# State-space layer followed by a top-two mixture-of-experts feed-forward network

A Trainium2 kernel in raw Bass, and a series of changes to it. Each change is traced through the code, then its result is given.

The kernel places its SBUF and PSUM buffers by hand and orders the queues of SP, Pool, DVE, ACT and PE with semaphores. After the state-space layer, its gated linear unit and a normalisation, DVE's `route` picks two experts per token for each of two halves, with logits and counts from PE in `bank[6]` and `bank[7]` and exponentials from ACT. Pool scatters the rows of `hx` (128 values, an id and a gate) into `xs_dram`, grouped by expert. SP reloads them in blocks of 128 rows through the 12 rows of `xs`, at places read from `btab`, while PE, ACT and DVE run each block through its expert's two matrices. `finish_block` scales each block by its gates and raises `yb_ready`, which releases Pool's scatter of the result and SP's refill of the `xs` row.

## The inputs

The reference program's inputs, by name, type and shape:

~~~text
L0_attn_x: float32 [2, 2048, 128]
L0_attn_in_W: float32 [128, 128]
L0_attn_in_b: float32 [128]
L0_attn_log_dt: float32 [128]
L0_attn_C: float32 [128, 32, 2]
L0_attn_log_A_real: float32 [128, 32]
L0_attn_A_imag: float32 [128, 32]
L0_attn_D_skip: float32 [128]
L0_attn_glu_W: float32 [256, 128]
L0_attn_glu_b: float32 [256]
L0_attn_out_W: float32 [128, 128]
L0_attn_out_b: float32 [128]
L0_ffn_router_w: float32 [128, 14]
L0_ffn_rms_w: float32 [14, 128]
L0_ffn_w1: float32 [14, 128, 256]
L0_ffn_w2: float32 [14, 256, 128]
L0_ffn_rms_w_s: float32 [2, 128]
L0_ffn_w1_s: float32 [2, 128, 256]
L0_ffn_w2_s: float32 [2, 256, 128]
~~~

## The kernel

This version passes the check below. Parts that the changes do not touch are left out, as marked.

~~~python
from contextlib import ExitStack
import numpy as np
import concourse.bass as bass
from concourse import mybir
F32 = mybir.dt.float32
U32 = mybir.dt.uint32
ALU = mybir.AluOpType
ACT = mybir.ActivationFunctionType
AX = mybir.AxisListType
P = 128
LN_EPS = 1e-5
RMS_EPS = 1.1920929e-07
PI = float(np.pi)
MAGIC = 12582912.0
LOG2E = float(np.log2(np.e))
LN2_HI = 0.693359375
LN2_LO = float(np.log(2.0) - 0.693359375)
TWO_PI = 6.2831850
FACT = [1.0, 1.0, 2.0, 6.0, 24.0, 120.0, 720.0, 5040.0, 40320.0, 362880.0]
def build_kernel(nc, x, in_w, in_b, log_dt, c_par, log_a, a_imag, d_skip, glu_w, glu_b,
                 out_w, out_b, router_w, rms_w, w1, w2, rms_ws, w1s, w2s, out):
    B, L, D = x.shape
    N = a_imag.shape[1]
    NT = B * L // P
    NC = L // P
    NPAIR = D // 2
    NG, HG = 4, D // 4
    PG = HG // 2
    NX = D // 4
    E, ES, HID = w1.shape[0], w1s.shape[0], w1.shape[2]
    EA, HC = E + ES, HID // P
    TOKENS = B * L
    ROUTES = 2 * TOKENS
    STEP = 6
    NBLK = -(-(ROUTES // P + E - 1) // STEP) * STEP
    UNROLL = 2 * STEP
    LOOPS = (NBLK - STEP) // UNROLL
    LOADS = NBLK - STEP + UNROLL
    RB = TOKENS // P + 1
    NULL = E * RB
    NROW = (NULL + 1) * P
    NB, BT = 2, NT // 2
    BE = BT * E
    ROW = D + 2
    NOWHERE = 1 << 20
    CH = NT // 4
    HALF = NC // 2
    assert (NBLK - STEP) % UNROLL == 0 and (B, L, D, N) == (2, 2048, 128, 32) and (E, ES, HID) == (14, 2, 256)
    ctx = ExitStack()
    with ctx:
        def sb(name, shape, dt=F32):
            return ctx.enter_context(nc.sbuf_tensor(name, shape, dt))
        def sem(name):
            return ctx.enter_context(nc.semaphore(name))
        bank = [ctx.enter_context(nc.psum_tensor(f"bank{i}", [P, 512], F32)) for i in range(8)]
# ... lines 56 to 128 left out
        ksb = sb("ksb", [HG, NG, 256])
        stats = sb("stats", [P, NT, 6])
        mv = sb("mv", [P, NT, 2])
        ve = sb("ve", [P, NT])
        vars2 = sb("vars2", [P, CH, 2, 4])
        root0 = sb("root0", [P, CH, 2, 4])
        roott = sb("roott", [P, CH, 2, 4])
        roots = sb("roots", [P, CH, 2, 4])
        rs0 = sb("rs0", [P, NT])
        rs1 = sb("rs1", [P, NT])
        rstd = sb("rstd", [P, NT])
        nmr = sb("nmr", [P, NT])
        upper = sb("upper", [P, P])
        ones = sb("ones", [P, P])
        rank_w = sb("rank_w", [P, 448])
        first = sb("first", [P, BE])
        region = sb("region", [P, E])
        blk = sb("blk", [P, LOADS])
        xinit = sb("xinit", [P, ROW])
        rw = sb("rw", [P, E])
        rmsn = sb("rmsn", [EA, P])
        rmsT = sb("rmsT", [P, EA])
        ybi = sb("ybi", [P, STEP])
        col = [sb(f"col{i}", [P, NT]) for i in range(8)]
        e14 = [sb(f"e14_{i}", [P, E]) for i in range(4)]
        m12 = sb("m12", [P, NT, 2])
        pos = sb("pos", [P, 2, NT], U32)
        etab = sb("etab", [P, NBLK + STEP], U32)
        btab = sb("btab", [P, LOADS], U32)
        ptab = sb("ptab", [P, E], U32)
        xs_dram = nc.dram_tensor("xs_dram", [NROW, ROW], F32, kind="Internal")
        y_dram = nc.dram_tensor("y_dram", [ROUTES, D], F32, kind="Internal")
        ab_dram = nc.dram_tensor("ab_dram", [D, 2 * N], F32, kind="Internal")
        kp_dram = nc.dram_tensor("kp_dram", [D, 256], F32, kind="Internal")
        par_in = sem("par_in")
        x_in = [sem(f"x_in{g}") for g in range(4)]
        w_in = sem("w_in")
        b_in = sem("b_in")
        const_ready = sem("const_ready")
        pool_step = sem("pool_step")
        dve_step = sem("dve_step")
        act_step = sem("act_step")
        ab_ready = sem("ab_ready")
        ab_out = sem("ab_out")
        abb_in = [sem(f"abb_in{g}") for g in range(NG)]
        abb_used = sem("abb_used")
        turns_ready = sem("turns_ready")
        psin_ready = sem("psin_ready")
        em_ready = sem("em_ready")
        var_ready = sem("var_ready")
        rs_ready = sem("rs_ready")
        btab_ready = sem("btab_ready")
        m12_zero = sem("m12_zero")
        pads_out = sem("pads_out")
        xn_ready = sem("xn_ready")
        scaled = sem("scaled")
        xn_act = sem("xn_act")
        wT_ps = sem("wT_ps")
        wT_ready = sem("wT_ready")
        xnT_ps = sem("xnT_ps")
        xnT_ready = sem("xnT_ready")
        u_ps = sem("u_ps")
        u_ready = sem("u_ready")
        r0_ready = sem("r0_ready")
        mag_ready = sem("mag_ready")
# ... lines 194 to 238 left out
        scale_ready = sem("scale_ready")
        h0_ready = sem("h0_ready")
        ids_ready = sem("ids_ready")
        hx_ready = sem("hx_ready")
        hT_ps = sem("hT_ps")
        hT_ready = sem("hT_ready")
        r_ps = sem("r_ps")
        rstd_ready = sem("rstd_ready")
        lg_ready = sem("lg_ready")
        ex_ready = sem("ex_ready")
        m_ready = sem("m_ready")
        rank_ps = sem("rank_ps")
        pos_ready = sem("pos_ready")
        sh_ps = sem("sh_ps")
        sh_ready = sem("sh_ready")
        so_ps = sem("so_ps")
        so_added = sem("so_added")
        rows_out = sem("rows_out")
        xs_in = [sem(f"xs_in{z}") for z in range(UNROLL)]
        pool_turn = sem("pool_turn")
        xt_ps = sem("xt_ps")
        xt_ready = sem("xt_ready")
        wc_ready = sem("wc_ready")
        hid_ps = sem("hid_ps")
        act_ready = sem("act_ready")
        yb_ps = sem("yb_ps")
        yb_ready = sem("yb_ready")
        yb_out = [sem(f"yb_out{z}") for z in range(STEP)]
        y_in = [sem(f"y_in{g}") for g in range(4)]
# ... lines 268 to 270 left out
        def table_product(engine, g, r):
            return engine.tensor_tensor(v1[:, g * HG:(g + 1) * HG, r], mag[:, g].rearrange("p (h n) -> p h n", h=HG),
                                        trig[:, g % 2, r].rearrange("p (h n) -> p h n", h=HG), ALU.mult)
        def weigh_states(engine, link, b, lo, hi):
            c = slice(NC * b + lo, NC * b + hi)
            shape = [P, 2, NX, hi - lo]
            engine.tensor_tensor(mul1[:, :, :, c], lw[:, 1:3, :].unsqueeze(3).broadcast_to(shape), st[:, :, :, c], ALU.mult)
            link(engine.tensor_tensor(mul2[:, :, :, c], lw[:, 5, :].unsqueeze(1).unsqueeze(3).broadcast_to(shape),
                                      st[:, ::-1, :, c], ALU.mult))
            return engine.tensor_tensor(mul1[:, :, :, c], mul1[:, :, :, c], mul2[:, :, :, c], ALU.add)
        def state_copy(k, r, b, lo, hi):
            m, e = k // 2, k % 2
            return (s_bd[64 * e + 32 * r:64 * e + 32 * r + 32, m::2, e, NC * b + lo + 1:NC * b + hi + 1],
                    mul1[32 * k:32 * k + 32, r, :, NC * b + lo:NC * b + hi])
        def y_tiles(i):
            return y_sb[:, :, 16 * i:16 * i + 16].rearrange("p c (x k) -> p c x k", k=4)
        block = ctx.enter_context(nc.Block())
        @block.sync
        def _(sp):
# ... lines 290 to 298 left out
            for g in range(NG):
                src = bass.AP(ab_dram, g * HG * 2 * N, [[0, P], [1, HG * 2 * N]])
                sp.dma_start(abb[g].rearrange("p h c -> p (h c)"), src).then_inc(abb_in[g], 16)
            for g in range(NG):
# ... lines 303 to 312 left out
                if g == 3:
                    sp.wait_ge(r0_ready, 4)
                    sp.wait_ge(xnT_ps, 8)
                src = bass.AP(kp_dram, g * HG * 256, [[1, P], [256, HG], [1, P]])
                sp.dma_start(hank[g], src).then_inc(hank_in[g], 16)
            sp.wait_ge(xinit_ready, 1)
            sp.dma_start(xs_dram.ap()[NULL * P:NROW, :], xinit[:]).then_inc(pads_out, 16)
            sp.wait_ge(btab_ready, 1)
            for e in range(E):
                r = sp.value_load(ptab[0:1, e:e + 1], min_val=0, max_val=(NULL - 1) * P)
                sp.dma_start(xs_dram.ap()[bass.ds(r, P), :], xinit[:]).then_inc(pads_out, 16)
            sp.wait_ge(pads_out, 16 * (E + 1))
            xs_rows = xs_dram.ap().rearrange("(b p) c -> p b c", p=P)
            def load_rows(n, z0, routed=None):
                _, places = nc.values_load_multi_w_load_instructions(
                    btab[0:1, bass.ds(n, 4)], engines=[mybir.EngineType.SP], min_val=0, max_val=NULL)
                if routed is not None:
                    sp.wait_ge(rows_out, routed)
                for z, r in enumerate(places, z0):
                    sp.dma_start(xs[:, z, :], xs_rows[:, bass.ds(r, 1), :]
                                 .rearrange("p b c -> p (b c)")).then_inc(xs_in[z], 16)
            for z in range(0, UNROLL, 4):
                load_rows(z, z, 16 * 2 * NT if z == 0 else None)
            with sp.Fori(0, LOOPS) as it:
                for z in range(0, UNROLL, 4):
                    sp.wait_ge(yb_ready, it * UNROLL + (z + 4 + 2))
                    load_rows(it * UNROLL + (UNROLL + z), z)
            y_tok = y_dram.ap().rearrange("(i p k) d -> p i (k d)", p=P, k=2)
            for z in range(STEP):
                sp.wait_ge(yb_out[z], 16 * (NBLK // STEP))
            for g in range(4):
                rows = slice(8 * g, 8 * g + 8)
                sp.dma_start(yl[:, rows], y_tok[:, rows]).then_inc(y_in[g], 16)
            out_tok = out.rearrange("b (c p) d -> p (b c) d", p=P)
            for g in range(4):
                rows = slice(8 * g, 8 * g + 8)
                sp.wait_ge(sum_ready, g + 1)
                sp.dma_start(out_tok[:, rows], x_sb[:, rows]).then_inc(out_done, 16)
            for z in range(UNROLL):
                sp.wait_ge(xs_in[z], 16 * (LOADS // UNROLL))
            sp.wait_ge(out_done, 64)
        @block.gpsimd
        def _(pool):
            g_ = nc.gpsimd
            steps = [0]
            def link(ins):
                steps[0] += 1
                ins.then_inc(pool_step, 1)
                pool.wait_ge(pool_step, steps[0])
            link(g_.memset(ident[:], 0.0))
            link(g_.affine_select(out=ident[:], in_=ident[:], compare_op=ALU.not_equal, fill=1.0,
# ... lines 364 to 375 left out
            def power(g):
                pool.wait_ge(var_ready, g + 1)
                g_.tensor_tensor(rs0[:, 8 * g:8 * g + 8], ve[:, 8 * g:8 * g + 8], mhalf[:, 8 * g:8 * g + 8],
                                 ALU.pow).then_inc(rs_ready, 1)
            tt, ts = g_.tensor_tensor, g_.tensor_scalar
            pool.wait_ge(em_ready, 1)
            pool.wait_ge(psin_ready, 1)
            tS, cb, lr, li, er, gr, gi, tmp = t
            ar, ai = e33[:, 1:N + 1], aim[:]
# ... lines 385 to 395 left out
            link(tt(tmp[:], er[:], ar, ALU.mult))
            link(tt(gr[:], gr[:], tmp[:], ALU.subtract))
            tt(gi[:], li[:], ar, ALU.mult)
            link(tt(tmp[:], er[:], ai, ALU.mult))
# ... lines 400 to 406 left out
            tt(er[:], er[:], tS[:], ALU.add)
            link(tt(cb[:], cb[:], tmp[:], ALU.subtract))
            ts(q2[:, 0, :], er[:], 2.0, None, ALU.mult)
            link(ts(q2[:, 1, :], cb[:], -2.0, None, ALU.mult))
            tt(er[:], q2[:, 0, :], lr[:], ALU.mult)
            tt(tS[:], q2[:, 1, :], li[:], ALU.mult)
            tt(cb[:], q2[:, 0, :], li[:], ALU.mult)
            link(tt(tmp[:], q2[:, 1, :], lr[:], ALU.mult))
            tt(q1[:, 2, :], er[:], tS[:], ALU.add)
            tt(q1[:, 3, :], cb[:], tmp[:], ALU.subtract)
            tt(q1[:, 0, :], mag128[:], cs128[:], ALU.mult)
            link(tt(q1[:, 1, :], mag128[:], sn[:, 1, :], ALU.mult))
            g_.engine_nop().then_inc(q_ready, 1)
            power(0)
            for g in range(NG):
                pool.wait_ge(mag_ready, g + 1)
                pool.wait_ge(trig_ready, g + 1)
                table_product(g_, g, 1).then_inc(v1_pool, 1)
            power(1)
            power(2)
            power(3)
            link(g_.memset(ones[:], 1.0))
            link(g_.affine_select(out=upper[:], in_=ones[:], compare_op=ALU.is_gt, fill=0.0,
                                  base=0, pattern=[[1, P]], channel_multiplier=-1))
            g_.iota(rank_w[:], pattern=[[0, NT], [-1, E]], base=E, channel_multiplier=0,
                    allow_small_or_imprecise_dtypes=True)
            g_.iota(region[:], pattern=[[RB * P, E]], base=0, channel_multiplier=0,
                    allow_small_or_imprecise_dtypes=True)
            g_.iota(blk[:], pattern=[[1, LOADS]], base=0, channel_multiplier=0,
                    allow_small_or_imprecise_dtypes=True)
            g_.memset(m12[:], 0.0).then_inc(m12_zero, 1)
            link(g_.memset(first[:], 1.0))
            link(g_.memset(first[:].rearrange("p (e i) -> p e i", e=E)[:, :, 0:1], 0.0))
            for g in range(4):
                rows = slice(8 * g, 8 * g + 8)
                pool.wait_ge(*((xn_ready, g + 1) if g < 3 else (xn_act, 1)))
                link(g_.tensor_tensor(x_sb[:, rows], x_sb[:, rows], xn[:, rows], ALU.add))
                g_.tensor_tensor(x_sb[:, rows], x_sb[:, rows], outb_bc[:].unsqueeze(1).broadcast_to([P, 8, D]),
                                 ALU.add).then_inc(r0_ready, 1)
            pool.wait_ge(v1_dve, NG)
            pool.wait_ge(v1_pool, NG)
            g_.memset(area[:, 8192:12288], 0.0).then_inc(sbd_zero, 1)
            pool.wait_ge(scan_half, 1)
            for b in range(B):
                weigh_states(g_, link, b, 0, HALF).then_inc(mul_pool, 1)
            pool.wait_ge(yq_ps, 8)
            ids = hx[:, :, :, D:D + 1].bitcast(U32).rearrange("p i k o -> p i (k o)")
            g_.iota(ids, pattern=[[2 * P, NT], [1, 2]], base=0, channel_multiplier=2).then_inc(ids_ready, 1)
            for c in range(CH):
                pool.wait_ge(q2_ready, c + 1)
                src, r0, tmp = vars2[:, c], root0[:, c], roott[:, c]
                link(tt(r0, src, mhalf[:, 0:8].rearrange("p (a i) -> p a i", a=2), ALU.pow))
                link(tt(tmp, r0, r0, ALU.mult))
                link(tt(tmp, tmp, src, ALU.mult))
                link(ts(tmp, tmp, -0.5, 1.5, ALU.mult, ALU.add))
                link(tt(roots[:, c], r0, tmp, ALU.mult))
                g_.engine_nop().then_inc(scale_ready, 1)
                k = slice(4 * c, 4 * c + 4)
                link(tt(rstd[:, k], roots[:, c, 0], roots[:, c, 1], ALU.mult))
                tt(rstd[:, k], rstd[:, k], vars2[:, c, 0], ALU.mult).then_inc(rstd_ready, 1)
            pool.wait_ge(ids_ready, 1)
            for b in range(NB):
                pool.wait_ge(hx_ready, CH // NB * (b + 1))
                pool.wait_ge(pos_ready, b + 1)
                for i in range(BT * b, BT * b + BT):
                    for k in range(2):
                        pool.indirect_dma_start(out=xs_dram.ap(), out_offset=bass.IndirectOffsetOnAxis(ap=pos[:, k, i:i + 1], axis=0),
                                                in_=hx[:, i, k, :], in_offset=None, bounds_check=NROW - 1,
                                                oob_is_err=False).then_inc(rows_out, 16)
            last_row = pool.to_reg(ROUTES - 1)
            def send_block(z):
                pool.indirect_dma_start(out=y_dram.ap(), out_offset=bass.IndirectOffsetOnAxis(ap=ybi[:, z:z + 1].bitcast(U32), axis=0),
                                        in_=yb[:, z, :], in_offset=None, bounds_check=last_row,
                                        oob_is_err=False).then_inc(yb_out[z], 16)
            for z in range(STEP):
                pool.wait_ge(yb_ready, z + 1 + 2)
                send_block(z)
            with pool.Fori(0, LOOPS) as it:
                for z in range(UNROLL):
                    pool.wait_ge(yb_ready, it * UNROLL + (STEP + z + 1 + 2))
                    g_.sem_inc(pool_turn, 1)
                    send_block(z % STEP)
        @block.vector
        def _(dve):
            v = nc.vector
            steps = [0]
            def link(ins):
                steps[0] += 1
                ins.then_inc(dve_step, 1)
                dve.wait_ge(dve_step, steps[0])
            dve.wait_ge(par_in, 64)
            link(v.tensor_scalar(p33[:], p33[:], -87.0, 88.0, ALU.max, ALU.min))
            link(v.tensor_scalar(z33[:], p33[:], LOG2E, MAGIC + 127.0, ALU.mult, ALU.add))
            link(v.tensor_scalar(q33[:], z33[:], -(MAGIC + 127.0), None, ALU.add))
            link(v.scalar_tensor_tensor(out=r33[:], in0=q33[:], scalar=-LN2_HI, in1=p33[:], op0=ALU.mult, op1=ALU.add))
            link(v.scalar_tensor_tensor(out=r33[:], in0=q33[:], scalar=-LN2_LO, in1=r33[:], op0=ALU.mult, op1=ALU.add))
            link(v.tensor_scalar(q33[:], r33[:], 1.0 / FACT[7], None, ALU.mult))
            for k in (6, 5, 4, 3, 2, 1):
                link(v.scalar_tensor_tensor(out=q33[:], in0=q33[:], scalar=1.0 / FACT[k], in1=r33[:],
                                            op0=ALU.add, op1=ALU.mult))
            link(v.tensor_scalar(z33[:].bitcast(U32), z33[:].bitcast(U32), 23, None, ALU.logical_shift_left))
            link(v.scalar_tensor_tensor(out=e33[:], in0=q33[:], scalar=1.0, in1=z33[:], op0=ALU.add, op1=ALU.mult))
            v.tensor_scalar(ab[:, 0, :], e33[:, 1:N + 1], e33[:, 0:1], -1.0, ALU.mult, ALU.mult)
# ... lines 510 to 515 left out
            link(v.tensor_tensor(fr[:], fr[:], frq[:], ALU.subtract))
            v.tensor_scalar(frq[:].bitcast(U32), fr[:].bitcast(U32), 0x7FFFFFFF, None, ALU.bitwise_and).then_inc(turns_ready, 1)
            link(v.tensor_scalar(ey[:], ab[:, 0, :], -24.0, 1.0 / 32, ALU.max, ALU.mult))
            link(v.tensor_scalar(em[:], ey[:], 1.0 / FACT[9], None, ALU.mult))
# ... lines 520 to 526 left out
            link(v.tensor_tensor(den[:], den[:], inv[:], ALU.add))
            v.reciprocal(inv[:], den[:]).then_inc(em_ready, 1)
            def ln_stats(g):
                dve.wait_ge(x_in[g], 16)
                for i in range(8 * g, 8 * g + 8):
                    last = v.bn_stats(stats[:, i, :], x_sb[:, i, :])
                link(last)
                for i in range(8 * g, 8 * g + 8):
                    last = v.bn_aggr(mv[:, i, :], stats[:, i, :])
                link(last)
                v.tensor_scalar(ve[:, 8 * g:8 * g + 8], mv[:, 8 * g:8 * g + 8, 1], LN_EPS, None,
                                ALU.add).then_inc(var_ready, 1)
            def ln_scale(g):
                c = slice(8 * g, 8 * g + 8)
                dve.wait_ge(rs_ready, g + 1)
                link(v.tensor_tensor(rs1[:, c], rs0[:, c], rs0[:, c], ALU.mult))
                link(v.tensor_tensor(rs1[:, c], rs1[:, c], ve[:, c], ALU.mult))
                link(v.tensor_scalar(rs1[:, c], rs1[:, c], -0.5, 1.5, ALU.mult, ALU.add))
                link(v.tensor_tensor(rstd[:, c], rs1[:, c], rs0[:, c], ALU.mult))
                if g == 3:
                    v.scalar_tensor_tensor(out=nmr[:, c], in0=mv[:, c, 0], scalar=-1.0, in1=rstd[:, c],
                                           op0=ALU.mult, op1=ALU.mult).then_inc(scaled, 1)
            def ln_norm(g):
                ln_scale(g)
                for i in range(8 * g, 8 * g + 8):
                    last = v.tensor_scalar(xn[:, i, :], x_sb[:, i, :], mv[:, i, 0:1], rstd[:, i:i + 1],
                                           ALU.subtract, ALU.mult)
                last.then_inc(xn_ready, 1)
# ... lines 555 to 570 left out
            def evict_u(i):
                dve.wait_ge(u_ps, i + 1)
                src = bank[2 + i % 2][:].rearrange("p (c h) -> p h c", c=4)
                v.tensor_tensor(u[:, :, 4 * i:4 * i + 4], src, inb_bc[:].unsqueeze(2).broadcast_to([P, D, 4]),
                                ALU.add).then_inc(u_ready, 1)
            def real_half(g):
                dve.wait_ge(mag_ready, g + 1)
                dve.wait_ge(trig_ready, g + 1)
                table_product(v, g, 0).then_inc(v1_dve, 1)
            def evict_k(g):
                dve.wait_ge(k_ps, g + 1)
                link(v.tensor_copy(ksb[:, g, 127:255], bank[7][HG * g:HG * g + HG, 0:P]))
                v.tensor_tensor(ksb[:, g, 127:128], ksb[:, g, 127:128], dskip[:, g:g + 1], ALU.add).then_inc(k_ready, 1)
# ... lines 584 to 660 left out
            def glu(c):
                dve.wait_ge(sg_ready, c + 1)
                if c >= 2:
                    dve.wait_ge(o_ps, c - 1)
                v.scalar_tensor_tensor(out=aT[:, c % 2], in0=bank[2][:], scalar=glub[:, 0:1], in1=sg[:, c % 2],
                                       op0=ALU.add, op1=ALU.mult).then_inc(aT_ready, 1)
            def residual(c):
# ... lines 668 to 677 left out
                link(last)
                v.tensor_scalar(vars2[:, c, 1], mv[:, 4 * c:4 * c + 4, 1], LN_EPS, None, ALU.add)
                link(v.tensor_scalar(vars2[:, c, 0], mv[:, 4 * c:4 * c + 4, 1], 1.0 + RMS_EPS, RMS_EPS * LN_EPS,
                                     ALU.mult, ALU.add))
                v.engine_nop().then_inc(q2_ready, 1)
            def normalise(c):
                dve.wait_ge(scale_ready, c + 1)
                for i in range(4 * c, 4 * c + 4):
                    last = v.tensor_scalar(hx[:, i, 0, 0:D], x_sb[:, i, :], mv[:, i, 0:1], roots[:, c, 0, i - 4 * c:i - 4 * c + 1],
                                           ALU.subtract, ALU.mult)
                last.then_inc(h0_ready, 1)
            dve.wait_ge(yq_ps, 8)
            for i in range(CH + 2):
# ... lines 691 to 694 left out
                if 0 <= i - 2 < CH:
                    normalise(i - 2)
            def te(a):
                return a.rearrange("p (i e) -> p i e", e=E)
            def tb(a):
                return a.unsqueeze(2).broadcast_to([P, BT, E])
            ei = "p (e i) -> p e i"
            after, nb, cnb, wgt = [x_[:] for x_ in e14]
            def route(b):
                bt = slice(BT * b, BT * b + BT)
                lg, gt, oh1, oh2, sc, p2, cntT, incl, slot = [a_[:, BE * b:BE * b + BE] for a_ in rt]
                mx, z1, m1_, m2_, r1, gs, _, _ = [c_[:, bt] for c_ in col]
                rank = rank_w[:, 0:BE]
                dve.wait_ge(r_ps, b + 1)
                dve.wait_ge(rstd_ready, CH // NB * (b + 1))
                link(v.tensor_tensor(te(lg), te(bank[6 + b][:, 0:BE]), tb(rstd[:, bt]), ALU.mult))
                link(v.tensor_reduce(mx, te(lg), AX.X, ALU.max))
                def choose(best, values, out_):
                    link(v.tensor_tensor(te(sc), te(values), tb(best), ALU.is_equal))
                    link(v.tensor_tensor(sc, sc, rank, ALU.mult))
                    link(v.tensor_reduce(r1, te(sc), AX.X, ALU.max))
                    return v.tensor_tensor(te(out_), te(sc), tb(r1), ALU.is_equal)
                link(choose(mx, lg, oh1))
                link(v.scalar_tensor_tensor(out=p2, in0=oh1, scalar=-3e38, in1=lg, op0=ALU.mult, op1=ALU.add))
                link(v.tensor_reduce(m2_, te(p2), AX.X, ALU.max))
                link(choose(m2_, p2, oh2))
                v.tensor_tensor(p2, oh1, oh2, ALU.add).then_inc(m_ready, 1)
                v.tensor_tensor(te(lg), te(lg), tb(mx), ALU.subtract)
                v.tensor_tensor(m12[:, bt, 1], m2_, mx, ALU.subtract).then_inc(lg_ready, 1)
                dve.wait_ge(rank_ps, b + 1)
                link(v.tensor_copy(cntT.rearrange(ei, e=E), te(bank[6 + b][:, 0:BE]).rearrange("p i e -> p e i")))
                link(v.tensor_tensor_scan(incl, first[:], cntT, 0.0, ALU.mult, ALU.add))
                before = region[:] if b == 0 else after
                link(v.tensor_tensor(cntT, incl, cntT, ALU.subtract))
                link(v.tensor_tensor(cntT.rearrange(ei, e=E), cntT.rearrange(ei, e=E), before.unsqueeze(2).broadcast_to([P, E, BT]), ALU.add))
                v.tensor_tensor(after, before, incl.rearrange(ei, e=E)[:, :, BT - 1], ALU.add)
                link(v.tensor_tensor(te(slot), te(bank[6 + b][:, BE:2 * BE]), cntT.rearrange(ei, e=E).rearrange("p e i -> p i e"), ALU.add))
                link(v.tensor_tensor(oh1, oh1, slot, ALU.mult))
                link(v.tensor_tensor(oh2, oh2, slot, ALU.mult))
                v.tensor_reduce(mx, te(oh1), AX.X, ALU.add)
                link(v.tensor_reduce(z1, te(oh2), AX.X, ALU.add))
                v.tensor_copy(pos[:, 0, bt], mx)
                link(v.tensor_copy(pos[:, 1, bt], z1))
                dve.wait_ge(ex_ready, b + 1)
                v.tensor_tensor(m1_, m12[:, bt, 0], m12[:, bt, 1], ALU.add)
                link(v.tensor_reduce(z1, te(gt), AX.X, ALU.add))
                link(v.scalar_tensor_tensor(out=gs, in0=z1, scalar=1e-9, in1=m1_, op0=ALU.mult, op1=ALU.add))
                link(v.reciprocal(gs, gs))
                for k in range(2):
                    last = v.tensor_tensor(hx[:, bt, k, D + 1], m12[:, bt, k], gs, ALU.mult)
                last.then_inc(pos_ready, 1)
            def add_shared(c):
                dve.wait_ge(so_ps, c + 1)
                rows = x_sb[:, 4 * c:4 * c + 4]
                v.tensor_tensor(rows, bank[4 + c % 2][:].rearrange("p (i d) -> p i d", i=4), rows,
                                ALU.add).then_inc(so_added, 1)
            dve.wait_ge(m12_zero, 1)
            route(0)
            route(1)
            v.tensor_copy(ptab[0:1], after[0:1])
            link(v.tensor_tensor(nb[0:1], after[0:1], region[0:1], ALU.subtract))
            link(v.tensor_scalar(nb[0:1], nb[0:1], 1.0 / P, (P - 1) / P - 0.5 + 1.0 / (2 * P), ALU.mult, ALU.add))
            link(v.tensor_scalar(nb[0:1], nb[0:1], MAGIC, None, ALU.add))
            link(v.tensor_scalar(nb[0:1], nb[0:1], -MAGIC, None, ALU.add))
            link(v.tensor_tensor_scan(cnb[0:1], ones[0:1, 0:E], nb[0:1], 0.0, ALU.mult, ALU.add))
            link(v.tensor_scalar(wgt[0:1], nb[0:1], -1.0, float(RB), ALU.mult, ALU.add))
            link(v.tensor_scalar(wgt[0:1, E - 1:E], nb[0:1, E - 1:E], 0.0, float(2 * NULL), ALU.mult, ALU.add))
            ended = v2_flat[0:1, 5120:5120 + LOADS * E].rearrange("p (b e) -> p b e", e=E)
            esum, bsum = rt[4][0:1, 0:LOADS], rt[5][0:1, 0:LOADS]
            link(v.tensor_tensor(ended, cnb[0:1].unsqueeze(1).broadcast_to([1, LOADS, E]),
                                 blk[0:1, :].unsqueeze(2).broadcast_to([1, LOADS, E]), ALU.is_le))
            link(v.tensor_reduce(esum, ended[:, :, 0:E - 1], AX.X, ALU.add))
            link(v.tensor_scalar(etab[0:1, :], esum[:, 0:NBLK + STEP], float(HID), None, ALU.mult))
            link(v.tensor_tensor(ended, ended, wgt[0:1].unsqueeze(1).broadcast_to([1, LOADS, E]), ALU.mult))
            link(v.tensor_reduce(bsum, ended, AX.X, ALU.add))
            link(v.tensor_tensor(bsum, bsum, blk[0:1, :], ALU.add))
            v.tensor_scalar(btab[0:1, :], bsum, float(NULL), None, ALU.min).then_inc(btab_ready, 1)
            for c in range(CH):
                add_shared(c)
            dve.wait_ge(o_ps, CH)
            v.engine_nop().then_inc(yb_ready, 2)
            def fetch_weights(at, z):
                r = dve.value_load(etab[0:1, bass.ds(at, 1)], min_val=0, max_val=(E - 1) * HID)
                v.tensor_copy(wc[:, z % STEP], v1_flat.rearrange("p (w m) -> p w m", w=2)[:, :, bass.ds(r, HID)]).then_inc(wc_ready, 1)
            dve.wait_ge(ew2_in, 16 * 2 * HC)
            for z in range(STEP - 1):
                fetch_weights(z, z)
            def finish_block(n, z):
                row = z % UNROLL
                z = z % STEP
                dve.wait_ge(yb_ps, n + 4)
                v.tensor_copy(ybi[:, z:z + 1].bitcast(U32), xs[:, row, D:D + 1].bitcast(U32))
                v.tensor_scalar(yb[:, z], bank[4 + z % 2][:, 0:D], xs[:, row, D + 1:D + 2], None,
                                ALU.mult).then_inc(yb_ready, 1)
                fetch_weights(n + STEP - 1, z + STEP - 1)
            for z in range(STEP):
                finish_block(z, z)
            with dve.Fori(0, LOOPS) as it:
                for z in range(UNROLL):
                    dve.wait_ge(yb_out[z % STEP], it * (16 * UNROLL // STEP) + 16 * (1 + z // STEP))
                    finish_block(it * UNROLL + (STEP + z), STEP + z)
            for g in range(4):
# ... lines 797 to 801 left out
        def _(act):
            a = nc.scalar
            steps = [0]
            def link(ins):
                steps[0] += 1
                ins.then_inc(act_step, 1)
                act.wait_ge(act_step, steps[0])
# ... lines 809 to 818 left out
            def evict_xnT(i):
                act.wait_ge(xnT_ps, i + 1)
                if i >= 2:
                    act.wait_ge(u_ps, i - 1)
                a.copy(xnT[:, i % 2, :], bank[i % 2][:]).then_inc(xnT_ready, 1)
# ... lines 824 to 829 left out
            def magnitude(g):
                act.wait_ge(abb_in[g], 16)
                a.activation(mag[:, g].rearrange("p (h n) -> p h n", h=HG), abb[g][:, :, 0:N], ACT.Exp,
                             scale=srow[:, 0:1]).then_inc(mag_ready, 1)
            def sines(g):
                act.wait_ge(arg_ready, g + 1)
                a.activation(trig[:, g % 2, 1], trig[:, g % 2, 1], ACT.Sin, scale=TWO_PI)
                a.activation(trig[:, g % 2, 0], trig[:, g % 2, 0], ACT.Sin, scale=-TWO_PI,
                             bias=halfpi[:]).then_inc(trig_ready, 1)
# ... lines 839 to 851 left out
            def evict_v2(g):
                for i in range(4 * g, 4 * g + 4):
                    act.wait_ge(v2_ps, i + 1)
                    a.copy(v2[:, 4 * i:4 * i + 4, :], bank[4 + i % 3][:]
                           .rearrange("p (q s) -> p q s", q=4)).then_inc(v2_act, 1)
            def normalise_x(g):
                act.wait_ge(scaled, 1)
                for i in range(8 * g, 8 * g + 8):
                    last = a.activation(xn[:, i, :], x_sb[:, i, :], ACT.Identity, bias=nmr[:, i:i + 1],
                                        scale=rstd[:, i:i + 1])
                last.then_inc(xn_act, 1)
# ... lines 863 to 918 left out
                a.copy(y_tiles(i), bank[i][:].rearrange("p (x k c) -> p c x k", x=4, k=4)).then_inc(y_ready, 1)
            def copy_yT(c):
                act.wait_ge(yT_ps, c + 1)
                if c >= 2:
                    act.wait_ge(ag_ps, c - 1)
                a.copy(yT[:, c % 2], bank[c % 2][:]).then_inc(yT_ready, 1)
            def gate_glu(c):
                act.wait_ge(ag_ps, c + 1)
                if c >= 2:
                    act.wait_ge(aT_ready, c - 1)
                a.activation(sg[:, c % 2], bank[3][:], ACT.Sigmoid, bias=glub[:, 1:2]).then_inc(sg_ready, 1)
            def exp_logits(b):
                act.wait_ge(m12_zero, 1)
                act.wait_ge(lg_ready, b + 1)
                chosen = m12[:, BT * b:BT * b + BT].rearrange("p i k -> p (i k)")
                a.activation(chosen, chosen, ACT.Exp)
                a.activation(rt[1][:, BE * b:BE * b + BE], rt[0][:, BE * b:BE * b + BE], ACT.Exp).then_inc(ex_ready, 1)
            copy_yT(0)
            for i in range(CH + 3):
                if i < CH:
                    gate_glu(i)
                if i + 1 < CH:
                    copy_yT(i + 1)
                if i == CH + 2:
                    exp_logits(0)
                if 0 <= i - 3 < CH:
                    c = i - 3
                    k = slice(4 * c, 4 * c + 4)
                    act.wait_ge(h0_ready, c + 1)
                    a.copy(hx[:, k, 1, 0:D], hx[:, k, 0, 0:D]).then_inc(hx_ready, 1)
                    act.wait_ge(hT_ps, c + 1)
                    a.copy(h0T[:, 512 * c:512 * c + 512], bank[5][:]).then_inc(hT_ready, 1)
# ... lines 951 to 965 left out
            def copy_xsT(n, z):
                act.wait_ge(xt_ps, n + 1)
                act.wait_ge(hid_ps, n + 1)
                a.copy(xsT[:, z % 3], bank[z % 2][:, 0:P]).then_inc(xt_ready, 1)
            def silu(n, z):
                act.wait_ge(hid_ps, n + 4)
                act.wait_ge(yb_ps, n + 1)
                a.activation(act_sb[:, z % 3], bank[2 + z % 2][:, 0:HID], ACT.Silu).then_inc(act_ready, 1)
# ... lines 974 to 986 left out
        def _(pe):
# ... lines 988 to 994 left out
            def turn_xn(i):
                if i % 2 == 0:
                    pe.wait_ge(*((xn_ready, i // 2 + 1) if i < 6 else (xn_act, 1)))
                if i >= 2:
                    pe.wait_ge(xnT_ready, i - 1)
                for c in range(4):
                    last = mm(bank[i % 2][:, P * c:P * c + P], xn[:, 4 * i + c, :], exch[:], start=True, stop=True)
                last.then_inc(xnT_ps, 1)
            def project_in(i):
                pe.wait_ge(xnT_ready, i + 1)
                if i == 0:
                    pe.wait_ge(wT_ready, 1)
                if i >= 2:
                    pe.wait_ge(u_ready, i - 1)
                for c in range(4):
                    last = mm(bank[2 + i % 2][:, P * c:P * c + P], xnT[:, i % 2, P * c:P * c + P], wT[:, 0, :],
                              start=True, stop=True)
                last.then_inc(u_ps, 1)
# ... lines 1013 to 1027 left out
            def impulse(g):
                if g == 0:
                    pe.wait_ge(cbig_ready, 1)
                pe.wait_ge(v2_act, 4 * g + 4)
                for j in range(PG):
                    last = mm(bank[7][HG * g:HG * g + HG, 0:P], cbig[:, g, 32 * j:32 * j + 32], v2[:, PG * g + j, :],
                              start=(j == 0), stop=(j == PG - 1))
                last.then_inc(k_ps, 1)
# ... lines 1036 to 1093 left out
            def turn_y(c):
                if c >= 2:
                    pe.wait_ge(yT_ready, c - 1)
                for q in range(4):
                    last = tr(bank[c % 2][:, P * q:P * q + P], y_sb[:, 4 * c + q, :], ident[:])
                last.then_inc(yT_ps, 1)
            def glu_products(c):
                pe.wait_ge(yT_ready, c + 1)
                pe.wait_ge(aT_ready, c) if c else None
                mm(bank[2][:], wT[:, 1, :], yT[:, c % 2], start=True, stop=True)
                mm(bank[3][:], wT[:, 2, :], yT[:, c % 2], start=True, stop=True).then_inc(ag_ps, 1)
            def project_out(c):
                pe.wait_ge(aT_ready, c + 1)
                if c:
                    pe.wait_ge(x2_ready, c)
                for q in range(4):
                    last = mm(bank[4][:, P * q:P * q + P], aT[:, c % 2, P * q:P * q + P], wT[:, 3, :], start=True, stop=True)
                last.then_inc(o_ps, 1)
            def turn_h0(c):
                pe.wait_ge(h0_ready, c + 1)
                if c:
                    pe.wait_ge(hT_ready, c)
                for q in range(4):
                    last = tr(bank[5][:, P * q:P * q + P], hx[:, 4 * c + q, 0, 0:D], ident[:])
                last.then_inc(hT_ps, 1)
            def route(c):
                pe.wait_ge(hT_ready, c + 1)
                for i in range(4 * c, 4 * c + 4):
                    last = mm(bank[6 + i // BT][:, E * (i % BT):E * (i % BT) + E], h0T[:, P * i:P * i + P], rw[:],
                              start=True, stop=True)
                if (c + 1) % (CH // NB) == 0:
                    last.then_inc(r_ps, 1)
            def count_routes(b):
                pe.wait_ge(m_ready, b + 1)
                mm(bank[6 + b][:, 0:BE], ones[:], rt[5][:, BE * b:BE * b + BE], start=True, stop=True)
                mm(bank[6 + b][:, BE:2 * BE], upper[:], rt[5][:, BE * b:BE * b + BE], start=True, stop=True).then_inc(rank_ps, 1)
# ... lines 1130 to 1141 left out
            def shared_in(c):
                for e in range(ES * HC):
                    if c:
                        pe.wait_ge(sh_ready, 4 * c - 4 + e + 1)
                    mm(bank[e][:], w1_sb[:, E + e // HC, P * (e % HC):P * (e % HC) + P], h0T[:, 512 * c:512 * c + 512],
                       start=True, stop=True).then_inc(sh_ps, 1)
# ... lines 1148 to 1173 left out
            def turn_rows(n, loads, z):
                pe.wait_ge(xs_in[z % UNROLL], loads)
                pe.wait_ge(xt_ready, n + 1)
                tr(bank[z % 2][:, 0:P], xs[:, z % UNROLL, 0:D], ident[:]).then_inc(xt_ps, 1)
            def first_matrix(n, z):
                pe.wait_ge(xt_ready, n + 3)
                pe.wait_ge(wc_ready, n + 1)
                pe.wait_ge(act_ready, n + 1)
                for c in range(HC):
                    last = mm(bank[2 + z % 2][:, P * c:P * c + P], wc[:, z % STEP, 1, P * c:P * c + P], xsT[:, z % 3],
                              start=True, stop=True)
                last.then_inc(hid_ps, 1)
            def second_matrix(n, z):
                pe.wait_ge(act_ready, n + 3)
                pe.wait_ge(yb_ready, n + 1)
                for c in range(HC):
                    last = mm(bank[4 + z % 2][:, 0:D], act_sb[:, z % 3, P * c:P * c + P], wc[:, z % STEP, 0, P * c:P * c + P],
                              start=(c == 0), stop=(c == HC - 1))
                last.then_inc(yb_ps, 1)
# ... lines 1193 to 1206 left out
_INS = ['L0_attn_x', 'L0_attn_in_W', 'L0_attn_in_b', 'L0_attn_log_dt', 'L0_attn_C', 'L0_attn_log_A_real',
        'L0_attn_A_imag', 'L0_attn_D_skip', 'L0_attn_glu_W', 'L0_attn_glu_b', 'L0_attn_out_W', 'L0_attn_out_b',
        'L0_ffn_router_w', 'L0_ffn_rms_w', 'L0_ffn_w1', 'L0_ffn_w2', 'L0_ffn_rms_w_s', 'L0_ffn_w1_s', 'L0_ffn_w2_s']
def kernel(**inputs):
# ... lines 1211 to 1214 left out
    for name in _INS:
        a = np.ascontiguousarray(inputs[name])
        arrays[f"in_{name}"] = a
        args.append(nc.dram_tensor(f"in_{name}", a.shape, mybir.dt.from_np(a.dtype), kind="ExternalInput").ap())
    out = nc.dram_tensor("out_x", (2, 2048, 128), F32, kind="ExternalOutput").ap()
# ... lines 1220 to 1223 left out
~~~

## The check

Each version is built for the chip and then run in the instruction-level simulator with its race detector on. The run must end, and the outputs must be finite and agree with the reference within bounds. A version can fail by a data race (a PSUM bank conflict among them), a semaphore race, a deadlock, NaN or inf, wrong values, a read of memory that it has not written, or a refusal by the build. The simulator fills memory that was never written with NaN and refuses most reads of bytes that still belong to an earlier tile.

## Change 1, to the kernel above

~~~diff
--- before.py
+++ after.py
@@ -323,19 +323,17 @@
                 sp.dma_start(xs_dram.ap()[bass.ds(r, P), :], xinit[:]).then_inc(pads_out, 16)
             sp.wait_ge(pads_out, 16 * (E + 1))
             xs_rows = xs_dram.ap().rearrange("(b p) c -> p b c", p=P)
-            def load_rows(n, z0, routed=None):
-                _, places = nc.values_load_multi_w_load_instructions(
-                    btab[0:1, bass.ds(n, 4)], engines=[mybir.EngineType.SP], min_val=0, max_val=NULL)
-                if routed is not None:
-                    sp.wait_ge(rows_out, routed)
-                for z, r in enumerate(places, z0):
-                    sp.dma_start(xs[:, z, :], xs_rows[:, bass.ds(r, 1), :]
-                                 .rearrange("p b c -> p (b c)")).then_inc(xs_in[z], 16)
-            for z in range(0, UNROLL, 4):
-                load_rows(z, z, 16 * 2 * NT if z == 0 else None)
+            sp.wait_ge(rows_out, 16 * 2 * NT)
+            def load_rows(n, z):
+                r = sp.value_load(btab[0:1, bass.ds(n, 1)], min_val=0, max_val=NULL)
+                sp.dma_start(xs[:, z, :], xs_rows[:, bass.ds(r, 1), :]
+                             .rearrange("p b c -> p (b c)")).then_inc(xs_in[z], 16)
+            for z in range(UNROLL):
+                load_rows(z, z)
             with sp.Fori(0, LOOPS) as it:
-                for z in range(0, UNROLL, 4):
-                    sp.wait_ge(yb_ready, it * UNROLL + (z + 4 + 2))
+                for z in range(UNROLL):
+                    if z % 4 == 0:
+                        sp.wait_ge(yb_ready, it * UNROLL + (z + 4 + 2))
                     load_rows(it * UNROLL + (UNROLL + z), z)
             y_tok = y_dram.ap().rearrange("(i p k) d -> p i (k d)", p=P, k=2)
             for z in range(STEP):
~~~

The change replaces the four-at-a-time `btab` loads on SP with one `sp.value_load` and one DMA per row block, after a single earlier wait on `rows_out`. Two things are to be checked: whether the per-entry loads fit SP's registers and yield the same block places, and whether each `xs` row is refilled only after the `yb_ready` count that marks its last read.

SP's unrolled code holds 14 `ptab` loads, 12 calls of `load_rows` ahead of `Fori` and 12 in its body. Each call reads `btab[0:1, bass.ds(n, 1)]`, and its `r` is used by one DMA, where the replaced code kept four `places` alive; the total is 38 loaded values in both forms. DVE's `fetch_weights` carries the same kind of load 12 times in a loop body. The indices run from 0 to 11 and then up to 5 * 12 + 12 + 11 = 83, which is `LOADS - 1`. No more values are alive at once than before, and SP has passed `btab_ready`, so the registers suffice and the places are the same.

`rows_out` reaches 16 * 64 = 1024 from Pool's scatters, which await `hx_ready` and `pos_ready` and none of these DMAs. On the first trip the `yb_ready` thresholds are 6, 10 and 14; less the initial 2 they mean 4, 8 and 12 finished blocks, so rows 0 to 3, 4 to 7 and 8 to 11 are free in turn. `finish_block` raises the count after PE's transposition and with its own last read of the row. Each `xs_in[z]` receives 1 + 6 increments of 16, matching the closing wait for 112.

Verdict: it passes the check.

Result: the version passed the check.

## Change 2, to the kernel above

~~~diff
--- before.py
+++ after.py
@@ -748,7 +748,6 @@
                 rows = x_sb[:, 4 * c:4 * c + 4]
                 v.tensor_tensor(rows, bank[4 + c % 2][:].rearrange("p (i d) -> p i d", i=4), rows,
                                 ALU.add).then_inc(so_added, 1)
-            dve.wait_ge(m12_zero, 1)
             route(0)
             route(1)
             v.tensor_copy(ptab[0:1], after[0:1])
@@ -928,10 +927,7 @@
                     act.wait_ge(aT_ready, c - 1)
                 a.activation(sg[:, c % 2], bank[3][:], ACT.Sigmoid, bias=glub[:, 1:2]).then_inc(sg_ready, 1)
             def exp_logits(b):
-                act.wait_ge(m12_zero, 1)
                 act.wait_ge(lg_ready, b + 1)
-                chosen = m12[:, BT * b:BT * b + BT].rearrange("p i k -> p (i k)")
-                a.activation(chosen, chosen, ACT.Exp)
                 a.activation(rt[1][:, BE * b:BE * b + BE], rt[0][:, BE * b:BE * b + BE], ACT.Exp).then_inc(ex_ready, 1)
             copy_yT(0)
             for i in range(CH + 3):
~~~

The change removes both `m12_zero` waits and the in-place `Exp` over `m12` in `exp_logits`, keeping the Pool memset of `m12` and the gate arithmetic in `route`. Two things are to be checked: whether the memset of `m12` is ordered before the DVE write to `m12[:, bt, 1]`, and whether `m12` holds the exponentials that the gates need when `route` forms `m1_`.

Pool issues `g_.memset(m12[:], 0.0)` and next `link(g_.memset(first[:], 1.0))`, which waits for the second memset to complete. The Trainium skill, in "GPSIMD Engine Reference", has each core start an instruction after finishing its share of the one in front, and an instruction complete when all eight cores are done. Both memsets have then landed. Further down that queue Pool raises `rstd_ready`, and `route(b)` waits for 4 * (`b` + 1) of it before writing `m12[:, bt, 1]`. The order holds without `m12_zero`.

At the second place `m12[:, bt, 0]` is still the 0.0 of the memset, and `m12[:, bt, 1]` is the logit difference d = `m2_` - `mx`, zero or negative. The deleted activation turned these into 1 and exp(d). Now `m1_` = d and `gs` is about 1/d, since 1e-9 times `z1` is negligible beside an ordinary d. The gates become 0 * `gs` = 0 and d * `gs`, about 1, in place of 1/(1 + exp(d)) and exp(d)/(1 + exp(d)). The preferred expert is dropped and the second takes the full weight, so the outputs are wrong.

Verdict: it gives wrong values.

Result: the version gave wrong values.

~~~text
output 0 (2, 2048, 128): relative error 4.056e-01 (under 2e-2 is asked for); farthest at (0, 935, 29): -0.45018601417541504 for -5.831399440765381
~~~

## Change 3, to the kernel above

~~~diff
--- before.py
+++ after.py
@@ -178,7 +178,6 @@
         var_ready = sem("var_ready")
         rs_ready = sem("rs_ready")
         btab_ready = sem("btab_ready")
-        m12_zero = sem("m12_zero")
         pads_out = sem("pads_out")
         xn_ready = sem("xn_ready")
         scaled = sem("scaled")
@@ -434,7 +433,6 @@
                     allow_small_or_imprecise_dtypes=True)
             g_.iota(blk[:], pattern=[[1, LOADS]], base=0, channel_multiplier=0,
                     allow_small_or_imprecise_dtypes=True)
-            g_.memset(m12[:], 0.0).then_inc(m12_zero, 1)
             link(g_.memset(first[:], 1.0))
             link(g_.memset(first[:].rearrange("p (e i) -> p e i", e=E)[:, :, 0:1], 0.0))
             for g in range(4):
@@ -748,7 +746,6 @@
                 rows = x_sb[:, 4 * c:4 * c + 4]
                 v.tensor_tensor(rows, bank[4 + c % 2][:].rearrange("p (i d) -> p i d", i=4), rows,
                                 ALU.add).then_inc(so_added, 1)
-            dve.wait_ge(m12_zero, 1)
             route(0)
             route(1)
             v.tensor_copy(ptab[0:1], after[0:1])
@@ -928,10 +925,7 @@
                     act.wait_ge(aT_ready, c - 1)
                 a.activation(sg[:, c % 2], bank[3][:], ACT.Sigmoid, bias=glub[:, 1:2]).then_inc(sg_ready, 1)
             def exp_logits(b):
-                act.wait_ge(m12_zero, 1)
                 act.wait_ge(lg_ready, b + 1)
-                chosen = m12[:, BT * b:BT * b + BT].rearrange("p i k -> p (i k)")
-                a.activation(chosen, chosen, ACT.Exp)
                 a.activation(rt[1][:, BE * b:BE * b + BE], rt[0][:, BE * b:BE * b + BE], ACT.Exp).then_inc(ex_ready, 1)
             copy_yT(0)
             for i in range(CH + 3):
~~~

The change removes the Pool memset of `m12`, the `m12_zero` semaphore with its waits, and the `Exp` over `m12` in `exp_logits`. Two things are to be checked: whether `m12[:, bt, 1]` carries an exponential rather than a logit difference when the gates are formed, and whether `m12[:, bt, 0]` is written before `route` reads it into `m1_` and `hx`.

DVE writes `m12[:, bt, 1]` as `m2_` - `mx`, a difference of logits that is zero or negative. The activation `a.activation(chosen, chosen, ACT.Exp)` was the step that made it an exponential, and the diff deletes it. Column 1 therefore enters the gates as a plain difference, which is a fault in the values; those are compared only after the run has ended.

`m12` is its own tensor, `sb("m12", [P, NT, 2])`. Its column 0 took its zero from `g_.memset(m12[:], 0.0)`, which the in-place activation turned into 1. Both are gone, and the DVE write in `route` covers index 1 of each pair and leaves index 0 alone. In `route(0)`, after the `ex_ready` wait that `rt[1]` still satisfies, `v.tensor_tensor(m1_, m12[:, bt, 0], m12[:, bt, 1], ALU.add)` takes the 16 entries of column 0 in every partition. Those bytes have never been written, and this add is reached before any output exists, so it is where the version breaks; the product into `hx` would read the same column next.

Verdict: it reads memory that it has not written, or goes out of bounds.

Result: the version read memory that it had not written, or went out of bounds.

~~~text
RuntimeError: Attempt to read data for sbuf tensor m12 (id: 88) accessed memory that's uninitialized
~~~
